# A change to a kernel

A Trainium2 kernel in raw Bass. Each change is traced through the code before it is run; then its result is given, and at the end why.

## The inputs

From the reference program:

~~~python
kernel_name = 'mk_prb_d1_jaxref_r4_9f1a00'
~~~

The reference program's inputs, by name, type and shape:

~~~text
L0_attn_x: float32 [4, 1024, 256]
L0_attn_miu_x: float32 [1, 1, 256]
L0_attn_lambda_: float32 [5, 1, 1, 256]
L0_attn_A_lora: float32 [256, 160]
L0_attn_B_lora: float32 [5, 32, 256]
L0_attn_td_miu: float32 [1, 1, 256]
L0_attn_td_A: float32 [256, 64]
L0_attn_td_B: float32 [64, 256]
L0_attn_u: float32 [4, 64]
L0_attn_Wr: float32 [256, 256]
L0_attn_Wk: float32 [256, 256]
L0_attn_Wv: float32 [256, 256]
L0_attn_Wg: float32 [256, 256]
L0_attn_Wo: float32 [256, 256]
L0_attn_gn_gamma: float32 [256]
L0_attn_gn_beta: float32 [256]
L0_ffn_w_gate: float32 [704, 256]
L0_ffn_w_up: float32 [704, 256]
L0_ffn_w_down: float32 [256, 704]
~~~

## The kernel

This version passes the check below. Parts that the changes do not touch are left out, as marked.

~~~python
from contextlib import ExitStack
import concourse.bass as bass
from concourse import mybir
F32 = mybir.dt.float32
I32 = mybir.dt.int32
U32 = mybir.dt.uint32
ALU = mybir.AluOpType
ACT = mybir.ActivationFunctionType
AX = mybir.AxisListType
P = 128
B, T, C = 4, 1024, 256
L = 128
CHUNKS = T // L
HALVES = C // P
HS = 64
H = C // HS
UNITS = B * H
N = B * L
R_LORA, TD_R, MIXES = 32, 64, 5
I = 704
# ... lines 21 to 28 stand in the diff
GN_EPS = 1e-5 * H
MAGIC = 1.5 * 2.0 ** 22
BELOW = 1.0 - 2.0 ** -24
EXPONENT = 0x7F800000
MIU_X, LAMBDA, TD_MIU, U_BONUS, GAMMA, BETA = 0, 2, 12, 14, 16, 18
VECS = 20
HBS = HALVES * B
DT_AT = {m: 2 * HBS * L - 2 * HBS * L // m for m in LEVELS + [L]}
MASK_AT = {m: L - L // m for m in LEVELS}
class Count:
    def __init__(self):
        self.n, self.base, self.per_step, self.step = 0, 0, 0, 0
# ... lines 41 to 45 left out
        self.n, self.step = 0, step - 1
    def one(self):
        self.n += 1
        return 1
    def total(self):
        return self.step * self.per_step + (self.base + self.n)
def through(step, n=1):
    return step * n + n
def before(step, n=1):
    return step * n
def later(step):
    return not isinstance(step, int) or step > 0
def bcast(ap, n):
    shape = list(ap.shape) + [n]
    return ap.unsqueeze(len(ap.shape)).broadcast_to(shape)
def build(nc, x, vecs, w_lora, b_lora, td_a, td_b, w_proj, w_gu, w_dn, ident, masks, head_ones, out):
    with ExitStack() as ctx:
        def sb(name, shape, dt=F32):
            return ctx.enter_context(nc.sbuf_tensor(name, shape, dt))
        ident_sb = sb("ident_sb", [P, P])
        masks_sb = sb("masks_sb", [P, L], U32)
        vec = sb("vec", [P, VECS])
        wproj = sb("wproj", [P, 5, HALVES, C])
        walora = sb("walora", [P, HALVES, 2 * P])
        wblora = sb("wblora", [P, MIXES, C])
        wtda = sb("wtda", [P, HALVES, P])
# ... lines 72 to 78 stand in the diff
        xn = sb("xn", [P, B, C])
        lnst = sb("lnst", [P, B, 6])
        lns = sb("lns", [P, 4, B])
        xnt = sb("xnt", [P, HALVES * B, L + 1])
        xnt0 = xnt[:, :, 1:L + 1]
        xqt = sb("xqt", [P, HALVES, N])
        xv = sb("xv", [P, B * C])
        xmg = sb("xmg", [P, B * C])
        xq = sb("xq", [P, B * C])
        xsc = sb("xsc", [P, 2, B * C // BLOCK])
# ... lines 89 to 96 left out
        rr = sb("rr", [P, HBS, 2, L])
# ... lines 98 to 101 left out
        att = sb("att", [P, UNITS, L])
        ktok = sb("ktok", [P, HALVES * B, P])
        state = sb("state", [P, HALVES * B, HS])
        vb = sb("vb", [P, B, C])
        yy = sb("yy", [P, B, C])
        gnst = sb("gnst", [P, UNITS, 6])
        gns = sb("gns", [P, 5, UNITS])
# ... lines 109 to 117 stand in the diff
        fo = sb("fo", [P, B, C])
        ot = sb("ot", [P, B, C])
        pair = [ctx.enter_context(nc.psum_tensor(f"pair{n}", [P, 1024], F32)) for n in range(2)]
        ft = ctx.enter_context(nc.psum_tensor("ft", [P, 1024], F32))
        gu = ctx.enter_context(nc.psum_tensor("gu", [P, 1024], F32))
        dn = ft[:, 768:1024]
        def sem(name):
            return ctx.enter_context(nc.semaphore(name))
        s_const, s_raw = sem("s_const"), sem("s_raw")
        s_xl, s_store = sem("s_xl"), sem("s_store")
        s_txn, s_txq, s_lora, s_miu, s_tda, s_wmm = sem("s_txn"), sem("s_txq"), sem("s_lora"), sem("s_miu"), sem("s_tda"), sem("s_wmm")
        s_kmm, s_vmm, s_rmm, s_gmm, s_bonmm = sem("s_kmm"), sem("s_vmm"), sem("s_rmm"), sem("s_gmm"), sem("s_bonmm")
        s_lev, s_tk, s_ymm, s_kv, s_tyn, s_omm = sem("s_lev"), sem("s_tk"), sem("s_ymm"), sem("s_kv"), sem("s_tyn"), sem("s_omm")
# ... lines 131 to 147 stand in the diff
            def load(step):
                if later(step):
                    sp.wait_ge(s_res, before(step))
                    sp.wait_ge(s_xn, before(step))
                sp.dma_start(xl[:], x_v[step]).then_inc(s_xl, 16)
            def store(step):
                sp.wait_ge(s_att, through(step))
                sp.wait_ge(s_fo, through(step, 4))
                sp.dma_start(out_v[step], ot[:]).then_inc(s_store, 16)
            load(0)
            sp.wait_ge(s_clear, 1)
            sp.dma_start(vec[:], vecs).then_inc(s_const, 16)
            sp.dma_start(ident_sb[:], ident).then_inc(s_const, 16)
            sp.dma_start(walora[:, :, 0:MIXES * R_LORA], w_lora.rearrange("(h p) c -> p h c", p=P)).then_inc(s_const, 16)
            for f in range(4):
                sp.dma_start(wblora[R_LORA * f:R_LORA * (f + 1), f, :], b_lora[f]).then_inc(s_const, 16)
            sp.dma_start(wblora[0:R_LORA, 4, :], b_lora[4]).then_inc(s_const, 16)
# ... lines 165 to 172 stand in the diff
            load(2)
            store(0)
            with sp.Fori(2, CHUNKS - 1) as step:
# ... lines 176 to 179 left out
            sp.wait_ge(s_store, 16 * CHUNKS)
        @block.tensor
        def _(pe):
# ... lines 183 to 208 left out
            def gate_up(step, u):
# ... lines 210 to 216 left out
                for part in range(2):
                    for k in range(HALVES):
                        c0 = part * I + hh * HI
# ... lines 220 to 222 left out
            def hidden_transposes(step, b):
                pe.wait_ge(s_hx, before(step, 8) + 2 * b + 2)
                if b == 0:
                    pe.wait_ge(s_xqt, through(step))
                else:
                    pe.wait_ge(s_fo, before(step, 4) + b)
                for t in range(KT):
                    w = P if t < KT - 1 else REST
                    tr = pe.transpose(ft[0:w, t * P:(t + 1) * P], hx[:, b % 2, t * P:t * P + w], ident_sb[:])
                tr.then_inc(s_trh, 1)
# ... lines 233 to 238 left out
            def level(step, n):
# ... lines 240 to 242 left out
                    pe.wait_ge(s_rk, through(step))
                else:
                    pe.wait_ge(s_rup, before(step, 7) + n)
# ... lines 246 to 253 stand in the diff
                    mm = pe.matmul(to[:, hb * P:(hb + 1) * P].rearrange("p (q n m) -> p q n m", q=2, m=m), kk[:, hb, :], odd,
                                   start=True, stop=True)
                mm.then_inc(s_lev, 1)
# ... lines 257 to 264 stand in the diff
                        h, b = hb // B, hb % B
                        for hp in range(2):
                            u, c0 = 2 * hb + hp, h * P + hp * HS
                            pe.matmul(pair[0][:, u * HS:(u + 1) * HS], att[:, u, :], vv[:, b, c0:c0 + HS], start=True, stop=False)
                            mm = pe.matmul(pair[0][:, u * HS:(u + 1) * HS], rr[:, hb, hp, :], state[:, hb, :], start=False, stop=True)
# ... lines 270 to 276 stand in the diff
                    gate_up(prev, 4)
                if mixing:
                    if tail:
# ... lines 280 to 355 left out
                if mixing:
                    pe.wait_ge(s_v, through(step))
                    mix(G_MIX, pair[0])
                    if tail:
                        pe.wait_ge(s_att, through(prev))
                    else:
# ... lines 362 to 374 stand in the diff
                    for hb in range(HBS):
                        mm = pe.matmul(pair[1][:, 2 * hb:2 * hb + 2], rk[:, hb, :], bonus_w[:, hb // B, :], start=True, stop=True)
                    mm.then_inc(s_bonmm, 1)
            def levels(step, more=True):
# ... lines 379 to 387 left out
                hidden_transposes(step, 0)
                gate_up(step, 3)
                level(step, 5)
# ... lines 391 to 416 stand in the diff
            with pe.Fori(2, CHUNKS - 1) as step:
                front(step)
                levels(step)
            front(CHUNKS - 1)
            levels(CHUNKS - 1, more=False)
            front(CHUNKS, mixing=False)
        @block.scalar
        def _(act):
            def head_xnt(step):
                act.wait_ge(s_txn, through(step))
                if later(step):
                    act.wait_ge(s_xx, before(step, 5))
                    act.wait_ge(s_xm, before(step))
                    act.copy(xnt[:, :, 0:1], xnt[:, :, L:L + 1]).then_inc(act_own, act_did.one())
                    act.wait_ge(act_own, act_did.total())
                act.copy(xnt0, pair[1][:].rearrange("p (n t) -> p n t", t=L)).then_inc(s_xnt, 1)
            def head_xqt(step):
                act.wait_ge(s_txq, through(step))
# ... lines 435 to 440 stand in the diff
                    act.wait_ge(s_hm, before(step, 8) + u - 1)
                elif later(step):
                    act.wait_ge(s_hm, before(step, 8))
                act.activation(sg[:, u % 2, :], gu[:, 0:HI], ACT.Silu).then_inc(s_sg, 1)
            def hidden(step, b):
                act.wait_ge(s_trh, before(step, 4) + b + 1)
                if b:
                    act.wait_ge(s_dn, before(step, 4) + b)
                elif later(step):
                    act.wait_ge(s_dn, before(step, 4))
                act.copy(hxt[:, 0:KT - 1, :], ft[:, 0:(KT - 1) * P].rearrange("p (t n) -> p t n", n=P)).then_inc(act_own, act_did.one())
                act.copy(hxt[0:REST, KT - 1, :], ft[0:REST, (KT - 1) * P:KT * P]).then_inc(s_hxt, 1)
            def both(ap):
                return ap.rearrange("p (h n) -> p h n", h=HALVES)
            def front(step, mixing=True, tail=True):
# ... lines 456 to 480 left out
                if mixing:
# ... lines 482 to 487 left out
                    for h in range(HALVES):
                        act.activation(ee[:, h, :], pair[1][:, h * N:(h + 1) * N], ACT.Exp,
                                       bias=vec[:, TD_MIU + h:TD_MIU + h + 1]).then_inc(act_own, act_did.one())
                    act.wait_ge(act_own, act_did.total())
                    act.activation(dt[:, 0:HBS * L], ee[:].rearrange("p h n -> p (h n)"), ACT.Exp, scale=-1.0).then_inc(s_dec, 1)
                if tail:
# ... lines 494 to 496 left out
                    for h in range(HALVES):
                        ins = act.activation(zz[:, h, :], pair[0][:, h * N:(h + 1) * N], ACT.Identity,
                                             bias=vec[:, BETA + h:BETA + h + 1], scale=vec[:, GAMMA + h:GAMMA + h + 1])
# ... lines 500 to 512 left out
                if mixing:
# ... lines 514 to 516 left out
                    for q in range(2):
                        rows = slice(q * HS, q * HS + HS)
                        ins = act.copy(rr[rows, :, q, :], pair[1][rows, :].rearrange("p (n t) -> p n t", t=L))
# ... lines 520 to 532 stand in the diff
                    act.copy(fo[:], xl[:]).then_inc(s_res, 1)
            def levels(step, more=True):
                head_xqt(step)
                silu(step, 0)
                silu(step, 1)
                silu(step, 2)
# ... lines 539 to 570 stand in the diff
            levels(1)
            with act.Fori(2, CHUNKS - 1) as step:
                act_did.next_step(step)
                front(step)
                levels(step)
            act_did.next_step(CHUNKS - 1)
            front(CHUNKS - 1)
            levels(CHUNKS - 1, more=False)
# ... lines 579 to 585 stand in the diff
                v.tensor_scalar(sc[:, 0, :], sc[:, 0, :], 1.0 / 6.0, 1e-12, ALU.mult, ALU.max).then_inc(dve_own, dve_did.one())
                v.wait_ge(dve_own, dve_did.total())
                v.reciprocal(sc[:, 1, :], sc[:, 0, :]).then_inc(dve_own, dve_did.one())
                v.wait_ge(dve_own, dve_did.total())
                v.tensor_tensor(vbuf.rearrange("p (n k) -> p n k", k=BLOCK), blocks, bcast(sc[:, 1, :], BLOCK), ALU.mult).then_inc(dve_own, dve_did.one())
                v.wait_ge(dve_own, dve_did.total())
                v.tensor_scalar(mbuf.bitcast(I32), vbuf.bitcast(I32), EXPONENT, None, ALU.bitwise_and).then_inc(dve_own, dve_did.one())
# ... lines 593 to 608 stand in the diff
                v.wait_ge(dve_own, dve_did.total())
                return v.tensor_scalar(var, var, 1.0 / count, eps, ALU.mult, ALU.add)
            def head_stats(step):
                v.wait_ge(s_xl, through(step, 16))
# ... lines 613 to 635 stand in the diff
                    v.wait_ge(s_lora, before(step))
                for h in range(HALVES):
                    ins = v.scalar_tensor_tensor(xmt[:, h, :].rearrange("p (b t) -> p b t", b=B), dxt[:, h, :].rearrange("p (b t) -> p b t", b=B),
                                                 vec[:, MIU_X + h:MIU_X + h + 1], xnt0[:, h * B:(h + 1) * B, :], ALU.mult, ALU.add)
                    if h == 0:
                        ins.then_inc(dve_own, dve_did.one())
                ins.then_inc(s_xm, 1)
            def stream(step, f, n, src):
                v.wait_ge(s_miu, before(step, 5) + n + 1)
                if n == 0 and later(step):
                    v.wait_ge(s_gmm, before(step))
                for h in range(HALVES):
                    lam = vec[:, LAMBDA + 2 * f + h:LAMBDA + 2 * f + h + 1]
                    ins = v.scalar_tensor_tensor(xx[:, f, h, :], src[:, h * N:(h + 1) * N], lam, dxt[:, h, :], ALU.add, ALU.mult)
                    if h == 0:
                        ins.then_inc(dve_own, dve_did.one())
                ins.then_inc(s_mix, 1)
            def ffn_unit(step, u):
                v.wait_ge(s_sg, before(step, 8) + u + 1)
                v.tensor_tensor(hm[:], gu[:, 512:512 + HI], sg[:, u % 2, :], ALU.mult).then_inc(s_hm, 1)
                v.wait_ge(s_hm, before(step, 8) + u + 1)
                if u >= 2:
# ... lines 658 to 664 stand in the diff
                to = fo if b < B - 1 else ot
                if b == B - 1:
                    v.wait_ge(s_att, through(step))
                v.tensor_tensor(to[:, b, :], dn, to[:, b, :], ALU.add).then_inc(s_fo, 1)
            def rescale_queries(step, n):
                m = LEVELS[n]
                v.wait_ge(s_lev, before(step, 7) + n + 1)
# ... lines 672 to 697 stand in the diff
                mask = mask.unsqueeze(1).broadcast_to([P, UNITS, nb])
                if m > 1:
                    ins = v.copy_predicated(to[:, :, :, 1, :], bcast(mask, m), data)
                else:
                    ins = v.copy_predicated(to[:, :, :, 1, 0], mask, data[:, :, :, 0])
                ins.then_inc(s_msk, 1)
            def front(step, mixing=True, tail=True):
# ... lines 705 to 710 stand in the diff
                    v.wait_ge(s_vb, through(prev))
                    if later(prev):
                        v.wait_ge(s_tyn, before(prev))
                    v.tensor_tensor(yy[:].rearrange("p b (h j) -> p h b j", j=P), pair[0][:].rearrange("p (h b j) -> p h b j", b=B, j=P),
                                    vb[:].rearrange("p b (h j) -> p h b j", j=P), ALU.add).then_inc(s_y, 1)
                    v.wait_ge(s_y, through(prev))
                    for u in range(UNITS):
                        b, h = u // H, u % H
                        v.bn_stats(gnst[:, u, :], yy[:, b, h * HS:(h + 1) * HS]).then_inc(dve_own, dve_did.one())
# ... lines 720 to 726 left out
                    for q in range(2):
                        rows = slice(q * HS, q * HS + HS)
                        kv = pair[1][rows, :].rearrange("p (n j) -> p n j", j=P)[:, :, q * HS:(q + 1) * HS]
                        ins = v.tensor_tensor(state[rows, :, :], kv, state[rows, :, :], ALU.add)
                        if q == 0:
                            ins.then_inc(dve_own, dve_did.one())
                    ins.then_inc(s_state, 1)
                if mixing:
                    stream(step, W_MIX, 0, pair[0])
# ... lines 736 to 760 stand in the diff
                        ins = v.tensor_tensor(dt[:, DT_AT[2 * m]:DT_AT[2 * m] + HBS * L // (2 * m)], two[:, :, 0], two[:, :, 1], ALU.mult)
                        if m < LEVELS[-1]:
                            ins.then_inc(dve_own, dve_did.one())
                            v.wait_ge(dve_own, dve_did.total())
                    ins.then_inc(s_tree, 1)
                    v.wait_ge(s_r, through(step))
                    v.wait_ge(s_k, through(step))
                    if later(step):
                        v.wait_ge(s_bonmm, before(step))
# ... lines 770 to 775 stand in the diff
                v.wait_ge(s_bonmm, through(step))
                if later(step):
                    v.wait_ge(s_vb, before(step))
                v.tensor_copy(bon[:].rearrange("p b (h q) -> p h b q", q=2), pair[1][:, 0:UNITS].rearrange("p (h b q) -> p h b q", b=B, q=2)).then_inc(s_bon, 1)
# ... lines 780 to 790 left out
                keep_level(step, 4)
                if more:
# ... lines 793 to 822 stand in the diff
            front(1)
            levels(1)
# ... lines 825 to 829 left out
            front(CHUNKS - 1)
            levels(CHUNKS - 1, more=False)
            front(CHUNKS, mixing=False)
        @block.gpsimd
# ... lines 834 to 842 stand in the diff
                pool.wait_ge(s_xnt, through(step))
                if later(step):
                    pool.wait_ge(s_xm, before(step))
                    pool.wait_ge(s_mix, before(step, 5))
                pool.tensor_tensor(dxt[:].rearrange("p h (b t) -> p (h b) t", b=B), xnt[:, :, 0:L], xnt0, ALU.subtract).then_inc(s_dx, 1)
            def add_x(step, f, n):
                pool.wait_ge(s_mix, before(step, 5) + n + 1)
                x3 = xx[:, f].rearrange("p h (b t) -> p (h b) t", b=B)
                pool.tensor_tensor(x3, x3, xnt0, ALU.add).then_inc(s_xx, 1)
            def scale_hidden(step, u):
                pool.wait_ge(s_hqn, before(step, 8) + u + 1)
                if u % 2 == 0 and u >= 4:
# ... lines 855 to 863 stand in the diff
                if n:
# ... lines 865 to 874 stand in the diff
                if mixing:
                    shift(step)
                if tail:
                    pool.wait_ge(s_gnvar, through(prev))
# ... lines 879 to 884 stand in the diff
                if tail:
# ... lines 886 to 917 stand in the diff
                    head_rstd(step + 1)
                scale_hidden(step, 3)
                rescale_keys(step, 5)
                rescale_keys(step, 6)
# ... lines 922 to 945 left out
def kernel(**inputs):
# ... lines 947 to 950 left out
    rows = [a["attn_miu_x"].reshape(1, C), a["attn_lambda_"].reshape(MIXES, C), a["attn_td_miu"].reshape(1, C),
# ... lines 952 to 981 left out
~~~

## The check

Each version is built for the chip and then run in the instruction-level simulator with its race detector on. The run must end, and the outputs must be finite and agree with the reference within bounds. A version can fail by a data race, a semaphore race, a deadlock, NaN or inf, wrong values, a read of memory that it has not written, or a refusal by the build. The simulator fills memory that was never written with NaN and refuses most reads of bytes that still belong to an earlier tile.

## Change 1, to the kernel above

~~~diff
--- before.py
+++ after.py
@@ -21,8 +21,12 @@
 BLOCK = 16
 HI = I // 2
 NB = HI // BLOCK
+MASKED = 5
 KT = -(-I // P)
 REST = I - (KT - 1) * P
+PIECE = I
+PIECES = 3 * C * I // P // PIECE
+GU_TILES = 2 * I // P
 LEVELS = [1 << n for n in range(7)]
 W_MIX, K_MIX, V_MIX, R_MIX, G_MIX = range(MIXES)
 LN_EPS = 1e-5
@@ -72,7 +76,8 @@
         wtdb = sb("wtdb", [P, C])
         bonus_w = sb("bonus_w", [P, HALVES, 2])
         expo = sb("expo", [P, UNITS])
-        raw = sb("raw", [P, 12 * HI])
+        wsc = sb("wsc", [P, 2, 2, PIECE // BLOCK])
+        raw = sb("raw", [P, 6 * PIECE])
         wgu = sb("wgu", [P, HALVES, 2 * I])
         wdn = sb("wdn", [P, KT, C])
         xl = sb("xl", [P, B, C])
@@ -109,9 +114,8 @@
         zz = sb("zz", [P, HALVES, N])
         sg = sb("sg", [P, 2, HI])
         hm = sb("hm", [P, HI])
-        hv = sb("hv", [P, HI])
-        hmg = sb("hmg", [P, HI])
-        hq = sb("hq", [P, 2, HI])
+        hv = sb("hv", [P, 2, HI])
+        hmg = sb("hmg", [P, 2, HI])
         hsc = sb("hsc", [P, 2, 2, NB])
         hx = sb("hx", [P, 2, I])
         hxt = sb("hxt", [P, KT, P])
@@ -131,17 +135,24 @@
         s_gu, s_trh, s_dn, s_wt = sem("s_gu"), sem("s_trh"), sem("s_dn"), sem("s_wt")
         s_res, s_xnt, s_lh, s_xqt, s_tdh, s_dec = sem("s_res"), sem("s_xnt"), sem("s_lh"), sem("s_xqt"), sem("s_tdh"), sem("s_dec")
         s_k, s_v, s_r, s_g, s_ktok, s_z0 = sem("s_k"), sem("s_v"), sem("s_r"), sem("s_g"), sem("s_ktok"), sem("s_z0")
-        s_sg, s_hxt, s_wev = sem("s_sg"), sem("s_hxt"), sem("s_wev")
+        s_sg, s_hxt, s_wev, s_keep = sem("s_sg"), sem("s_hxt"), sem("s_wev"), sem("s_keep")
         s_init, s_lnvar, s_xn, s_xm, s_mix, s_tree = sem("s_init"), sem("s_lnvar"), sem("s_xn"), sem("s_xm"), sem("s_mix"), sem("s_tree")
         s_bon, s_rup, s_msk, s_y, s_gnvar, s_state = sem("s_bon"), sem("s_rup"), sem("s_msk"), sem("s_y"), sem("s_gnvar"), sem("s_state")
         s_z, s_xqn, s_att, s_hm, s_hqn, s_fo, s_wq = sem("s_z"), sem("s_xqn"), sem("s_att"), sem("s_hm"), sem("s_hqn"), sem("s_fo"), sem("s_wq")
         s_clear, s_pinit, s_dx, s_xx, s_rk, s_kup, s_vb = sem("s_clear"), sem("s_pinit"), sem("s_dx"), sem("s_xx"), sem("s_rk"), sem("s_kup"), sem("s_vb")
-        s_gnr, s_lnr, s_yn, s_xq, s_hx = sem("s_gnr"), sem("s_lnr"), sem("s_yn"), sem("s_xq"), sem("s_hx")
+        s_lnr, s_yn, s_xq, s_hx, s_wsc = sem("s_lnr"), sem("s_yn"), sem("s_xq"), sem("s_hx"), sem("s_wsc")
         dve_own, act_own, pool_own = sem("dve_own"), sem("act_own"), sem("pool_own")
         dve_did, act_did, pool_did = Count(), Count(), Count()
         x_v = x.rearrange("b (c t) k -> c t b k", t=L)
         out_v = out.rearrange("b (c t) k -> c t b k", t=L)
         CONST_LOADS = 11
+        weight_groups = []
+        for j0 in range(0, GU_TILES, 4):
+            tiles = [(j * C + h * P, P) for j in range(j0, min(j0 + 4, GU_TILES)) for h in range(HALVES)]
+            weight_groups.append((-(-(tiles[-1][0] + P) // PIECE), tiles))
+        for t0 in range(0, KT, 4):
+            tiles = [(4 * PIECE + j * I + t * P, min(P, I - t * P)) for t in range(t0, min(t0 + 4, KT)) for j in range(HALVES)]
+            weight_groups.append((PIECES, tiles))
         block = ctx.enter_context(nc.Block())
         @block.sync
         def _(sp):
@@ -165,8 +176,8 @@
             sp.dma_start(wtda[:, :, 0:TD_R], td_a.rearrange("(h p) c -> p h c", p=P)).then_inc(s_const, 16)
             sp.dma_start(wtdb[0:TD_R, :], td_b).then_inc(s_const, 16)
             sp.dma_start(wproj[:].rearrange("p w h c -> p (w h) c"), w_proj.rearrange("(w p) c -> p w c", p=P)).then_inc(s_const, 16)
-            sp.dma_start(raw[:, 0:8 * HI].rearrange("p (j c) -> p j c", c=C), w_gu.rearrange("(j p) c -> p j c", p=P)).then_inc(s_raw, 16)
-            sp.dma_start(raw[:, 8 * HI:12 * HI].rearrange("p (j c) -> p j c", c=I), w_dn.rearrange("(j p) c -> p j c", p=P)).then_inc(s_raw, 16)
+            sp.dma_start(raw[:, 0:4 * PIECE].rearrange("p (j c) -> p j c", c=C), w_gu.rearrange("(j p) c -> p j c", p=P)).then_inc(s_raw, 16)
+            sp.dma_start(raw[:, 4 * PIECE:6 * PIECE].rearrange("p (j c) -> p j c", c=I), w_dn.rearrange("(j p) c -> p j c", p=P)).then_inc(s_raw, 16)
             sp.dma_start(masks_sb[:], masks).then_inc(s_raw, 16)
             sp.dma_start(bonus_w[:].rearrange("p h c -> p (h c)"), head_ones).then_inc(s_raw, 16)
             load(1)
@@ -246,8 +257,8 @@
                     pe.wait_ge(s_kup, before(step, 7) + n)
                 if n == 1:
                     pe.wait_ge(s_bon, through(step))
-                if n >= 2:
-                    pe.wait_ge(s_msk, before(step, 7) + n - 1)
+                if n >= 2 and n - 2 < MASKED:
+                    pe.wait_ge(s_msk, before(step, MASKED) + n - 1)
                 to = pair[n % 2]
                 for hb in range(HBS):
                     odd = rr[:, hb].rearrange("p q (n two m) -> p q n two m", two=2, m=m)[:, :, :, 1, :]
@@ -257,8 +268,9 @@
             def front(step, mixing=True, tail=True):
                 prev = step - 1
                 if tail:
-                    pe.wait_ge(s_msk, through(prev, 7))
+                    pe.wait_ge(s_keep, through(prev, 2))
                     pe.wait_ge(s_rup, through(prev, 7))
+                    pe.wait_ge(s_kup, through(prev, 7))
                     if later(prev):
                         pe.wait_ge(s_state, before(prev))
                     for hb in range(HBS):
@@ -270,7 +282,6 @@
                     mm.then_inc(s_ymm, 1)
                     if mixing:
                         pe.wait_ge(s_xnt, through(step))
-                    pe.wait_ge(s_kup, through(prev, 7))
                     for hb in range(HBS):
                         t = pe.transpose(pair[1][:, hb * P:(hb + 1) * P], kk[:, hb, :], ident_sb[:])
                     t.then_inc(s_tk, 1)
@@ -362,13 +373,11 @@
                         pe.wait_ge(s_mix, before(step, 5) + 4)
                     pe.wait_ge(s_xx, before(step, 5) + 4)
                     project(pair[1], 2, R_MIX).then_inc(s_rmm, 1)
-                if tail:
-                    hidden_transposes(prev, 3)
-                if mixing:
                     pe.wait_ge(s_mix, before(step, 5) + 5)
                     pe.wait_ge(s_xx, before(step, 5) + 5)
                     project(pair[0], 3, G_MIX).then_inc(s_gmm, 1)
                 if tail:
+                    hidden_transposes(prev, 3)
                     down(prev, 3)
                 if mixing:
                     pe.wait_ge(s_rk, through(step))
@@ -391,26 +400,22 @@
                 down(step, 0)
                 level(step, 6)
                 if more:
-                    pe.wait_ge(s_msk, before(step, 7) + 6)
+                    pe.wait_ge(s_keep, before(step, 2) + 1)
                     head_transposes(step + 1)
                 hidden_transposes(step, 1)
                 down(step, 1)
             pe.wait_ge(s_const, 16 * CONST_LOADS)
             head_transposes(0)
-            tiles = [raw[:, j * C + h * P:j * C + (h + 1) * P] for h in range(HALVES) for j in range(2 * I // P)]
-            tiles += [raw[:, 8 * HI + j * I + t * P:8 * HI + j * I + min((t + 1) * P, I)] for t in range(KT) for j in range(HALVES)]
-            pe.wait_ge(s_wq, 1)
-            pe.wait_ge(s_xnt, 1)
-            for n, src in enumerate(tiles):
-                g, slot = n // 8, n % 8
-                if slot == 0 and g >= 2:
+            front(0, tail=False)
+            for g, (pieces, tiles) in enumerate(weight_groups):
+                pe.wait_ge(s_wsc, pieces)
+                if g >= 2:
                     pe.wait_ge(s_wev, g - 1)
-                w = src.shape[1]
-                t = pe.transpose(pair[g % 2][0:w, slot * P:(slot + 1) * P], src, ident_sb[:])
-                if slot == 7 or n == len(tiles) - 1:
-                    t.then_inc(s_wt, 1)
-            pe.wait_ge(s_wev, -(-len(tiles) // 8))
-            front(0, tail=False)
+                to = ft if g % 2 else gu
+                for slot, (c0, w) in enumerate(tiles):
+                    t = pe.transpose(to[0:w, slot * P:(slot + 1) * P], raw[:, c0:c0 + w], ident_sb[:])
+                t.then_inc(s_wt, 1)
+            pe.wait_ge(s_wev, len(weight_groups))
             levels(0)
             front(1)
             levels(1)
@@ -435,6 +440,27 @@
                 if later(step):
                     act.wait_ge(s_gu, before(step, 8))
                 act.copy(xqt[:], ft[:].rearrange("p (h n) -> p h n", h=HALVES)).then_inc(s_xqt, 1)
+            def head_xn(step):
+                act.wait_ge(s_lnr, through(step))
+                if later(step):
+                    act.wait_ge(s_txn, before(step))
+                    act.wait_ge(s_xqn, before(step))
+                for b in range(B):
+                    ins = act.activation(xn[:, b, :], xl[:, b, :], ACT.Identity, bias=lns[:, 2, b:b + 1], scale=lns[:, 3, b:b + 1])
+                    if b < B - 1:
+                        ins.then_inc(act_own, act_did.one())
+                ins.then_inc(s_xn, 1)
+            def keep_block(step, n):
+                m = LEVELS[n]
+                act.wait_ge(s_msk, through(step, MASKED))
+                act.wait_ge(s_lev, before(step, 7) + n + 1)
+                for pair_of in range(L // (2 * m)):
+                    keys, queries = slice(2 * m * pair_of, 2 * m * pair_of + m), slice(2 * m * pair_of + m, 2 * m * (pair_of + 1))
+                    src = pair[n % 2][keys].rearrange("p (u n m) -> p u n m", u=UNITS, m=m)[:, :, pair_of, :]
+                    ins = act.copy(att[keys, :, queries], src)
+                    if pair_of < L // (2 * m) - 1:
+                        ins.then_inc(act_own, act_did.one())
+                ins.then_inc(s_keep, 1)
             def silu(step, u):
                 act.wait_ge(s_gu, before(step, 8) + u + 1)
                 if u >= 2:
@@ -520,13 +546,13 @@
                         if q == 0:
                             ins.then_inc(act_own, act_did.one())
                     ins.then_inc(s_r, 1)
-                if tail:
-                    hidden(prev, 3)
-                if mixing:
                     act.wait_ge(s_gmm, through(step))
                     if later(step):
                         act.wait_ge(s_z, before(step))
                     act.activation(gg[:], both(pair[0][:]), ACT.Silu).then_inc(s_g, 1)
+                if tail:
+                    hidden(prev, 3)
+                if mixing:
                     act.wait_ge(s_xl, through(step, 16))
                     if later(step):
                         act.wait_ge(s_att, before(step))
@@ -539,32 +565,28 @@
                 hidden(step, 0)
                 silu(step, 3)
                 if more:
+                    head_xn(step + 1)
+                keep_block(step, 5)
+                if more:
                     head_xnt(step + 1)
+                keep_block(step, 6)
                 hidden(step, 1)
             act.wait_ge(s_pinit, 1)
+            head_xn(0)
             act.wait_ge(s_const, 16 * CONST_LOADS)
             head_xnt(0)
-            nj = HALVES * 2 * I // P
-            total = nj + KT * HALVES
-            for g in range(-(-total // 8)):
+            front(0, tail=False)
+            for g, (_, tiles) in enumerate(weight_groups):
                 act.wait_ge(s_wt, g + 1)
-                n = g * 8
-                end = min(n + 8, total)
-                while n < end:
-                    if n < nj:
-                        h, j = n // (nj // 2), n % (nj // 2)
-                        e = min(end, (h + 1) * (nj // 2))
-                        ins = act.copy(wgu[:, h, j * P:(j + e - n) * P], pair[g % 2][:, (n % 8) * P:(n % 8 + e - n) * P])
-                    else:
-                        t, j = (n - nj) // 2, (n - nj) % 2
-                        e = n + 1
-                        w = P if t < KT - 1 else REST
-                        ins = act.copy(wdn[0:w, t, j * P:(j + 1) * P], pair[g % 2][0:w, (n % 8) * P:(n % 8 + 1) * P])
-                    n = e
-                    if n < end:
-                        ins.then_inc(act_own, act_did.one())
-                ins.then_inc(s_wev, 1)
-            front(0, tail=False)
+                src, n = (ft if g % 2 else gu), len(tiles) // 2
+                if 4 * g < GU_TILES:
+                    act.copy(wgu[:, :, 4 * g * P:(4 * g + n) * P].rearrange("p h (j c) -> p j h c", c=P),
+                             src[:, 0:2 * n * P].rearrange("p (j h c) -> p j h c", h=HALVES, c=P)).then_inc(s_wev, 1)
+                elif tiles[-1][1] == P:
+                    act.copy(wdn[:, 0:n, :], src[:, 0:n * C].rearrange("p (t c) -> p t c", c=C)).then_inc(s_wev, 1)
+                else:
+                    act.copy(wdn[:, KT - n:KT - 1, :], src[:, 0:(n - 1) * C].rearrange("p (t c) -> p t c", c=C)).then_inc(act_own, act_did.one())
+                    act.copy(wdn[0:REST, KT - 1, :], src[0:REST, (n - 1) * C:n * C]).then_inc(s_wev, 1)
             levels(0)
             act_did.next_step(1)
             front(1)
@@ -579,7 +601,7 @@
             front(CHUNKS, mixing=False)
         @block.vector
         def _(v):
-            def quantise(src, f, vbuf, mbuf, sc, last):
+            def quantise(src, vbuf, mbuf, sc):
                 blocks = src.rearrange("p (n k) -> p n k", k=BLOCK)
                 v.tensor_reduce(sc[:, 0, :], blocks, AX.X, ALU.max, apply_absolute_value=True).then_inc(dve_own, dve_did.one())
                 v.wait_ge(dve_own, dve_did.total())
@@ -593,16 +615,23 @@
                 v.wait_ge(dve_own, dve_did.total())
                 v.tensor_scalar(mbuf, mbuf, 1.0, MAGIC, ALU.max, ALU.mult).then_inc(dve_own, dve_did.one())
                 v.wait_ge(dve_own, dve_did.total())
-                v.scalar_tensor_tensor(vbuf, vbuf, BELOW, mbuf, ALU.mult, ALU.add).then_inc(dve_own, dve_did.one())
-                v.wait_ge(dve_own, dve_did.total())
-                return v.tensor_tensor(last, vbuf, mbuf, ALU.subtract)
-            def combine(st, o, count, eps):
+                return v.scalar_tensor_tensor(vbuf, vbuf, BELOW, mbuf, ALU.mult, ALU.add)
+            def weight_piece(n):
+                if n == 0:
+                    v.wait_ge(s_raw, 64)
+                if n >= 2:
+                    v.wait_ge(s_wsc, n - 1)
+                if n == 5:
+                    v.wait_ge(s_xq, 1)
+                vbuf, mbuf = (xv[:, 0:PIECE], xmg[:, 0:PIECE]) if n % 2 else (hv[:].rearrange("p u c -> p (u c)"), hmg[:].rearrange("p u c -> p (u c)"))
+                quantise(raw[:, n * PIECE:(n + 1) * PIECE], vbuf, mbuf, wsc[:, n % 2]).then_inc(s_wq, 1)
+            def combine(st, o, count, eps, sign=1):
                 m, var, d = o[:, 0, :], o[:, 1, :], o[:, 2, :]
                 v.tensor_tensor(m, st[:, :, 1], st[:, :, 4], ALU.add).then_inc(dve_own, dve_did.one())
                 v.tensor_tensor(d, st[:, :, 1], st[:, :, 4], ALU.subtract).then_inc(dve_own, dve_did.one())
                 v.tensor_tensor(var, st[:, :, 2], st[:, :, 5], ALU.add).then_inc(dve_own, dve_did.one())
                 v.wait_ge(dve_own, dve_did.total())
-                v.tensor_scalar(m, m, 0.5, None, ALU.mult).then_inc(dve_own, dve_did.one())
+                v.tensor_scalar(m, m, 0.5 * sign, None, ALU.mult).then_inc(dve_own, dve_did.one())
                 v.tensor_tensor(d, d, d, ALU.mult).then_inc(dve_own, dve_did.one())
                 v.wait_ge(dve_own, dve_did.total())
                 v.scalar_tensor_tensor(var, d, count / 4.0, var, ALU.mult, ALU.add).then_inc(dve_own, dve_did.one())
@@ -613,23 +642,14 @@
                 for b in range(B):
                     v.bn_stats(lnst[:, b, :], xl[:, b, :]).then_inc(dve_own, dve_did.one())
                 v.wait_ge(dve_own, dve_did.total())
-                combine(lnst, lns, C, LN_EPS).then_inc(s_lnvar, 1)
-            def head_xn(step):
-                v.wait_ge(s_lnr, through(step))
-                if later(step):
-                    v.wait_ge(s_txn, before(step))
-                    v.wait_ge(s_xqn, before(step))
-                for b in range(B):
-                    ins = v.tensor_scalar(xn[:, b, :], xl[:, b, :], lns[:, 0, b:b + 1], lns[:, 3, b:b + 1], ALU.subtract, ALU.mult)
-                    if b < B - 1:
-                        ins.then_inc(dve_own, dve_did.one())
-                ins.then_inc(s_xn, 1)
+                combine(lnst, lns, C, LN_EPS, sign=-1).then_inc(s_lnvar, 1)
             def head_quant(step):
                 v.wait_ge(s_xn, through(step))
                 if later(step):
-                    v.wait_ge(s_txq, before(step))
                     v.wait_ge(s_xq, before(step))
-                quantise(xn[:].rearrange("p b c -> p (b c)"), B * C, xv[:], xmg[:], xsc, xq[:]).then_inc(s_xqn, 1)
+                else:
+                    v.wait_ge(s_wsc, 4)
+                quantise(xn[:].rearrange("p b c -> p (b c)"), xv[:], xmg[:], xsc).then_inc(s_xqn, 1)
             def shift_mix(step):
                 v.wait_ge(s_dx, through(step))
                 if later(step):
@@ -658,7 +678,9 @@
                     v.wait_ge(s_hx, before(step, 8) + u - 1)
                 elif later(step):
                     v.wait_ge(s_hx, before(step, 8))
-                quantise(hm[:], HI, hv[:], hmg[:], hsc[:, u % 2], hq[:, u % 2, :]).then_inc(s_hqn, 1)
+                else:
+                    v.wait_ge(s_wsc, PIECES)
+                quantise(hm[:], hv[:, u % 2, :], hmg[:, u % 2, :], hsc[:, u % 2]).then_inc(s_hqn, 1)
             def add_down(step, b):
                 v.wait_ge(s_dn, before(step, 4) + b + 1)
                 v.wait_ge(s_res, through(step))
@@ -672,26 +694,20 @@
                 if n:
                     v.wait_ge(s_rup, before(step, 7) + n)
                 over = dt[:, DT_AT[m]:DT_AT[m] + HBS * L // m].rearrange("p (n k two) -> p n k two", n=HBS, two=2)[:, :, :, 0]
-                for q in range(2):
-                    rows = slice(q * HS, q * HS + HS)
-                    r = rr[rows, :, q, :].rearrange("p n (k two m) -> p n k two m", two=2, m=m)[:, :, :, 1, :]
-                    if m > 1:
-                        ins = v.tensor_tensor(r, r, bcast(over[rows], m), ALU.mult)
-                    else:
-                        ins = v.tensor_tensor(r[:, :, :, 0], r[:, :, :, 0], over[rows], ALU.mult)
-                    if q == 0:
-                        ins.then_inc(dve_own, dve_did.one())
-                ins.then_inc(s_rup, 1)
+                r = rr[HS:P, :, 1, :].rearrange("p n (k two m) -> p n k two m", two=2, m=m)[:, :, :, 1, :]
+                if m > 1:
+                    v.tensor_tensor(r, r, bcast(over[HS:P], m), ALU.mult).then_inc(s_rup, 1)
+                else:
+                    v.tensor_tensor(r[:, :, :, 0], r[:, :, :, 0], over[HS:P], ALU.mult).then_inc(s_rup, 1)
             def keep_level(step, n):
                 m = LEVELS[n]
                 nb = L // (2 * m)
                 v.wait_ge(s_pinit, 1)
                 v.wait_ge(s_lev, before(step, 7) + n + 1)
                 if n:
-                    v.wait_ge(s_msk, before(step, 7) + n)
+                    v.wait_ge(s_msk, before(step, MASKED) + n)
                 elif later(step):
                     v.wait_ge(s_ymm, before(step))
-                    v.wait_ge(s_msk, before(step, 7))
                 to = att[:].rearrange("p u (n two m) -> p u n two m", two=2, m=m)
                 data = pair[n % 2][:].rearrange("p (u n m) -> p u n m", u=UNITS, m=m)
                 mask = masks_sb[:, MASK_AT[m]:MASK_AT[m] + nb]
@@ -705,6 +721,9 @@
                 prev = step - 1
                 if mixing:
                     shift_mix(step)
+                if not tail:
+                    weight_piece(0)
+                    weight_piece(1)
                 if tail:
                     add_down(prev, 1)
                     v.wait_ge(s_ymm, through(prev))
@@ -736,25 +755,33 @@
                     stream(step, K_MIX, 1, pair[1])
                 if tail:
                     ffn_unit(prev, 5)
+                else:
+                    weight_piece(2)
                 if mixing:
                     stream(step, V_MIX, 2, pair[1])
+                    if not tail:
+                        weight_piece(3)
                     head_quant(step)
                 if tail:
                     v.wait_ge(s_z0, through(prev))
                     v.tensor_tensor(zz[:], zz[:], gg[:], ALU.mult).then_inc(s_z, 1)
                     add_down(prev, 2)
+                if mixing:
+                    stream(step, R_MIX, 3, pair[1])
+                if tail:
                     ffn_unit(prev, 6)
-                if mixing:
-                    stream(step, R_MIX, 3, pair[1])
-                if tail:
                     v.wait_ge(s_omm, through(prev))
                     v.wait_ge(s_fo, before(prev, 4) + 3)
                     if later(prev):
                         v.wait_ge(s_store, before(prev, 16))
                     v.tensor_tensor(ot[:], pair[1][:].rearrange("p (b c) -> p b c", b=B), fo[:], ALU.add).then_inc(s_att, 1)
+                if mixing:
+                    if not tail:
+                        weight_piece(4)
+                    stream(step, G_MIX, 4, pair[0])
+                if tail:
                     ffn_unit(prev, 7)
                 if mixing:
-                    stream(step, G_MIX, 4, pair[0])
                     v.wait_ge(s_dec, through(step))
                     for m in LEVELS:
                         two = dt[:, DT_AT[m]:DT_AT[m] + HBS * L // m].rearrange("p (n two) -> p n two", two=2)
@@ -770,6 +797,8 @@
                     v.tensor_tensor(rk[:], pair[1][:].rearrange("p (n t) -> p n t", t=L), kk[:], ALU.mult).then_inc(s_rk, 1)
                 if tail:
                     add_down(prev, 3)
+                else:
+                    weight_piece(5)
             def levels(step, more=True):
                 v.wait_ge(s_tree, through(step))
                 rescale_queries(step, 0)
@@ -793,30 +822,14 @@
                     head_stats(step + 1)
                 ffn_unit(step, 3)
                 rescale_queries(step, 5)
-                keep_level(step, 5)
                 add_down(step, 0)
-                if more:
-                    head_xn(step + 1)
                 rescale_queries(step, 6)
-                keep_level(step, 6)
             v.wait_ge(s_pinit, 1)
             head_stats(0)
             v.wait_ge(s_const, 16 * CONST_LOADS)
-            head_xn(0)
             v.wait_ge(s_raw, 64)
             for h in range(HALVES):
                 v.tensor_scalar(bonus_w[:, h, :], bonus_w[:, h, :], vec[:, U_BONUS + h:U_BONUS + h + 1], None, ALU.mult).then_inc(dve_own, dve_did.one())
-            for n in range(12):
-                piece = raw[:, n * HI:(n + 1) * HI]
-                v.wait_ge(dve_own, dve_did.total())
-                quantise(piece, HI, hv[:], hmg[:], hsc[:, 0], hq[:, 0, :]).then_inc(dve_own, dve_did.one())
-                v.wait_ge(dve_own, dve_did.total())
-                ins = v.tensor_tensor(piece.rearrange("p (n k) -> p n k", k=BLOCK), hq[:, 0, :].rearrange("p (n k) -> p n k", k=BLOCK),
-                                      bcast(hsc[:, 0, 0, :], BLOCK), ALU.mult)
-                if n < 11:
-                    ins.then_inc(dve_own, dve_did.one())
-            ins.then_inc(s_wq, 1)
-            v.wait_ge(s_wq, 1)
             front(0, tail=False)
             levels(0)
             dve_did.next_step(1)
@@ -834,9 +847,15 @@
         def _(pool):
             def head_rstd(step):
                 pool.wait_ge(s_lnvar, through(step))
-                pool.tensor_tensor(lns[:, 3, :], lns[:, 1, :], expo[:, 0:B], ALU.pow).then_inc(s_lnr, 1)
+                pool.tensor_tensor(lns[:, 3, :], lns[:, 1, :], expo[:, 0:B], ALU.pow).then_inc(pool_own, pool_did.one())
+                pool.wait_ge(pool_own, pool_did.total())
+                pool.tensor_tensor(lns[:, 2, :], lns[:, 0, :], lns[:, 3, :], ALU.mult).then_inc(s_lnr, 1)
             def head_scale(step):
                 pool.wait_ge(s_xqn, through(step))
+                if later(step):
+                    pool.wait_ge(s_txq, before(step))
+                pool.tensor_tensor(xq[:], xv[:], xmg[:], ALU.subtract).then_inc(pool_own, pool_did.one())
+                pool.wait_ge(pool_own, pool_did.total())
                 q3 = xq[:].rearrange("p (n k) -> p n k", k=BLOCK)
                 pool.tensor_tensor(q3, q3, bcast(xsc[:, 0, :], BLOCK), ALU.mult).then_inc(s_xq, 1)
             def shift(step):
@@ -855,9 +874,19 @@
                     pool.wait_ge(s_trh, before(step, 4) + u // 2 - 1)
                 elif u % 2 == 0 and later(step):
                     pool.wait_ge(s_trh, before(step, 4))
-                c0 = (u % 2) * HI
-                pool.tensor_tensor(hx[:, (u // 2) % 2, c0:c0 + HI].rearrange("p (n k) -> p n k", k=BLOCK),
-                                   hq[:, u % 2, :].rearrange("p (n k) -> p n k", k=BLOCK), bcast(hsc[:, u % 2, 0, :], BLOCK), ALU.mult).then_inc(s_hx, 1)
+                to = hx[:, (u // 2) % 2, (u % 2) * HI:(u % 2 + 1) * HI]
+                pool.tensor_tensor(to, hv[:, u % 2, :], hmg[:, u % 2, :], ALU.subtract).then_inc(pool_own, pool_did.one())
+                pool.wait_ge(pool_own, pool_did.total())
+                to = to.rearrange("p (n k) -> p n k", k=BLOCK)
+                pool.tensor_tensor(to, to, bcast(hsc[:, u % 2, 0, :], BLOCK), ALU.mult).then_inc(s_hx, 1)
+            def scale_weights(n):
+                pool.wait_ge(s_wq, n + 1)
+                piece = raw[:, n * PIECE:(n + 1) * PIECE]
+                vbuf, mbuf = (xv[:, 0:PIECE], xmg[:, 0:PIECE]) if n % 2 else (hv[:].rearrange("p u c -> p (u c)"), hmg[:].rearrange("p u c -> p (u c)"))
+                pool.tensor_tensor(piece, vbuf, mbuf, ALU.subtract).then_inc(pool_own, pool_did.one())
+                pool.wait_ge(pool_own, pool_did.total())
+                blocks = piece.rearrange("p (n k) -> p n k", k=BLOCK)
+                pool.tensor_tensor(blocks, blocks, bcast(wsc[:, n % 2, 0, :], BLOCK), ALU.mult).then_inc(s_wsc, 1)
             def rescale_keys(step, n):
                 m = LEVELS[n]
                 pool.wait_ge(s_lev, before(step, 7) + n + 1)
@@ -865,10 +894,14 @@
                     pool.wait_ge(s_kup, before(step, 7) + n)
                 over = dt[:, DT_AT[m]:DT_AT[m] + HBS * L // m].rearrange("p (n two) -> p n two", two=2)[:, :, 1]
                 k = kk[:].rearrange("p b (n two m) -> p (b n) two m", two=2, m=m)[:, :, 0, :]
+                before_r = dt[0:HS, DT_AT[m]:DT_AT[m] + HBS * L // m].rearrange("p (n k two) -> p n k two", n=HBS, two=2)[:, :, :, 0]
+                r = rr[0:HS, :, 0, :].rearrange("p n (k two m) -> p n k two m", two=2, m=m)[:, :, :, 1, :]
                 if m > 1:
-                    pool.tensor_tensor(k, k, bcast(over, m), ALU.mult).then_inc(s_kup, 1)
-                else:
-                    pool.tensor_tensor(k[:, :, 0], k[:, :, 0], over, ALU.mult).then_inc(s_kup, 1)
+                    pool.tensor_tensor(k, k, bcast(over, m), ALU.mult).then_inc(pool_own, pool_did.one())
+                    pool.tensor_tensor(r, r, bcast(before_r, m), ALU.mult).then_inc(s_kup, 1)
+                else:
+                    pool.tensor_tensor(k[:, :, 0], k[:, :, 0], over, ALU.mult).then_inc(pool_own, pool_did.one())
+                    pool.tensor_tensor(r[:, :, :, 0], r[:, :, :, 0], before_r, ALU.mult).then_inc(s_kup, 1)
             def front(step, mixing=True, tail=True):
                 prev = step - 1
                 y3 = yy[:].rearrange("p b (h j) -> p (b h) j", j=HS)
@@ -879,6 +912,9 @@
                     pool.tensor_tensor(gns[:, 3, :], gns[:, 1, :], expo[:], ALU.pow).then_inc(pool_own, pool_did.one())
                     pool.tensor_tensor(y3, y3, bcast(gns[:, 0, :], HS), ALU.subtract).then_inc(pool_own, pool_did.one())
                     scale_hidden(prev, 4)
+                else:
+                    scale_weights(0)
+                    scale_weights(1)
                 if mixing:
                     add_x(step, W_MIX, 0)
                     add_x(step, K_MIX, 1)
@@ -886,32 +922,40 @@
                     pool.wait_ge(pool_own, pool_did.total())
                     pool.tensor_tensor(y3, y3, bcast(gns[:, 3, :], HS), ALU.mult).then_inc(s_yn, 1)
                     scale_hidden(prev, 5)
+                else:
+                    scale_weights(2)
                 if mixing:
                     add_x(step, V_MIX, 2)
+                    if not tail:
+                        scale_weights(3)
                     head_scale(step)
+                if mixing:
+                    add_x(step, R_MIX, 3)
                 if tail:
                     scale_hidden(prev, 6)
-                if mixing:
-                    add_x(step, R_MIX, 3)
+                else:
+                    scale_weights(4)
+                if mixing:
+                    add_x(step, G_MIX, 4)
                 if tail:
                     scale_hidden(prev, 7)
-                if mixing:
-                    add_x(step, G_MIX, 4)
+                else:
+                    scale_weights(5)
             def levels(step, more=True):
                 pool.wait_ge(s_tree, through(step))
                 pool.wait_ge(s_rk, through(step))
                 rescale_keys(step, 0)
+                rescale_keys(step, 1)
+                scale_hidden(step, 0)
+                rescale_keys(step, 2)
+                scale_hidden(step, 1)
+                rescale_keys(step, 3)
                 pool.wait_ge(s_v, through(step))
                 pool.wait_ge(s_bon, through(step))
                 if later(step):
                     pool.wait_ge(s_y, before(step))
                 pool.tensor_tensor(vb[:].rearrange("p b (h j) -> p (b h) j", j=HS), vv[:].rearrange("p b (h j) -> p (b h) j", j=HS),
                                    bcast(bon[:].rearrange("p b h -> p (b h)"), HS), ALU.mult).then_inc(s_vb, 1)
-                rescale_keys(step, 1)
-                scale_hidden(step, 0)
-                rescale_keys(step, 2)
-                scale_hidden(step, 1)
-                rescale_keys(step, 3)
                 scale_hidden(step, 2)
                 rescale_keys(step, 4)
                 if more:
~~~

### Trace

1. The diff, hunk by hunk.
 - Constants: `MASKED`, `PIECE`=704, `PIECES`, `GU_TILES`.
 - Buffers: `wsc` is new, `raw` keeps its size, `hv`/`hmg` gain two slots, `hq` goes.
 - Semaphores: `s_keep` and `s_wsc` arrive, `s_gnr` leaves; `weight_groups` is built.
 - Sync: raw loads are renamed by `PIECE`.
 - Tensor: `s_msk` waits use 5 per step, `s_keep` guards the tail and `head_transposes`, the `s_kup` wait moves ahead of `s_ymm`, G precedes `hidden_transposes(prev, 3)`, and weight transposes use `gu`/`ft` after `front(0)`.
 - Scalar: new `head_xn` and `keep_block`, G Silu before `hidden(prev, 3)`, regrouped weight copies.
 - Vector: `quantise` drops its subtract, `weight_piece` is new, `combine` gets a sign, half of `rescale_queries` goes, and streams and FFN units are reordered.
 - Pool: `lns` row 2, subtracts, `scale_weights`, the `rr` half, and a later `vb`.

2. Weight geometry. `GU_TILES` = 1408/128 = 11 and `PIECES` = 3*256*704/128/704 = 6. `w_gu` fills 11*256 = 2816 = 4*704 columns and `w_dn` 2*704, so raw holds 4224, equal to 12*352. Groups 0 to 2 hold 8, 8 and 6 tiles, end at columns 1024, 2048 and 2816, and so need 2, 3 and 4 pieces. `KT`=6 and `REST`=64 give groups of 8 and 4 tiles, needing 6. For group 4, n=2: `wdn[:, 4:5, :]` takes columns 0:256 and `wdn[0:64, 5, :]` takes 256:512, which are slots 2 and 3. For group 2, n=3, `wgu` columns 1024:1408 take 768 columns ordered (j h c), as the tile list emits. Every index agrees.

3. Does a weight piece overwrite a buffer still in use? Even n use `hv`/`hmg`, odd n `xv`/`xmg[:, 0:704]`. Piece 2 waits `s_wsc`>=1, piece 3 >=2, piece 4 >=3, piece 5 >=4 and `s_xq`>=1. `head_quant(0)` waits `s_wsc`>=4, so piece 3 has left `xv`. `head_quant(1)` waits only `s_xq`>=1, reached before piece 5; however Vector has by then passed `v.wait_ge(s_wsc, PIECES)` in `ffn_unit(0, 0)`, so pool's read of piece 5 is over. `wsc` slots follow the same waits.

4. Does `front(0)` hang? Vector: shift_mix, pieces 0, 1, streams W, K, piece 2, V, piece 3, head_quant, R, piece 4, G, tree, rk, piece 5. Pool: shift, scales 0, 1, add W, K, scale 2, add V, scale 3, head_scale, add R, scale 4, add G, scale 5. Each pool wait is met by an earlier Vector item, and each `s_wsc` wait by an earlier pool item. PE and Scalar reach the weight groups after their own `front(0)`, and piece 5 does not depend on them. No cycle shows.

5. Do the groups collide in PSUM? Group g>=2 waits `s_wev`>=g-1, releasing the same tensor: group 2 needs group 0 copied, group 4 needs group 2. `levels(0)` follows `s_wev`>=5. In the printed lines `ft` carries hidden transposes, `dn` and what `head_xqt`, which opens `levels`, copies. The PE lines that write what `head_xqt` copies are left out. Since `down(prev, 3)` still writes `ft` late in `front`, nothing printed puts them ahead of the groups.

6. PE lost its early `s_xnt` wait. Its first mixing input depends on `s_xm`, behind `s_dx`, behind pool's `s_xnt` wait. `bonus_w`, once covered by `s_wq`, is written by Vector before `s_rk`, which PE awaits before `s_bonmm`. Both stay ordered.

7. `keep_block`. Level 5: m=32, two pairs, keys 0:32 and 64:96, queries 32:64 and 96:128. Level 6: keys 0:64, queries 64:128. `src` views 1024 as (16, L/(2m), m), the layout the level matmul writes, with keys on partitions, as the y matmul's `att[:, u, :]` contraction demands. Partition starts are 0 and 64. The values equal the masked copies.

8. Ordering of `att` and the pairs. PE level 5 waits `s_msk` +4, level 6 +5; both lie within five increments. `s_keep` +1 frees `pair[1]` for `head_transposes`; `s_keep` through 2 precedes the y matmul. Vector's next level 0 waits `s_ymm`, itself behind `s_keep` and hence the Scalar copies and `s_msk`. The removed own-`s_msk` wait is thereby covered.

9. Scalar in `levels`: silu 3, `head_xn`, keep 5, `head_xnt`, keep 6. `head_xn(step+1)` needs pool's `head_rstd`, after Vector's `head_stats`; neither needs later Scalar work. PE runs level 5, down 0, level 6, then waits `s_keep` +1. Level 6 needs `s_kup` and `s_rup` +6, behind unit 3, whose silu is issued already. The chain ends.

10. Is `lns` overwritten while Scalar reads rows 2 and 3? `head_stats(step+1)` waits `s_xl`; that load waited for `s_xn` of the earlier step. Closed. Sign: row 0 is -mean, row 2 is -mean*rstd, so `scale*x+bias` is right. `xn` rewrites wait both `s_txn` and `s_xqn`.

11. `rr` is now shared. Pool takes rows 0:64 of half 0, Vector rows 64:128 of half 1; these are the written rows. Pool starts after `s_rk`, and Vector passed `s_r` before that. Each level's `s_kup` comes from the second pool multiply; does it cover the k multiply? The Trainium skill's GPSIMD page says each core begins the next instruction only after its share, and completion needs all eight, so the earlier one is done. k and r are disjoint. PE takes `s_kup` 7 before y.

12. Pool's two-step operations, `xq`, `hx`, `raw` and `lns`, each wait `pool_own` between the two steps, which the cross-core warning asks for. `xq` waits `s_txq`; `hx` waits `s_trh`; `hv` slots are reused only after `s_hx` u-1. All operands are SBUF, which pool may access.

13. Reordered tail: Vector does stream R, unit 6, att, stream G, unit 7; pool add R, scale 6, add G, scale 7; PE projects G before `hidden_transposes(prev, 3)`; Scalar does Silu G before `hidden(prev, 3)`. These agree. The PE places of `gate_up` 6 and 7 and of the R mix are left out. `vb` moved after `rescale_keys(3)`; `s_bon` needs no pool work, and y waits `s_vb`.

14. Space: `hq` frees 2816 bytes, `hv` and `hmg` add 2816, `wsc` adds 704; growth is small. Semaphores rise by one.

15. Forecast: no fault follows from the printed lines. The riskiest new access is `head_quant(1)` writing `xv` after piece 5, closed by `v.wait_ge(s_wsc, PIECES)` in `ffn_unit`. The remaining doubt is the unprinted PE order in the tail.

Verdict before the run: it passes the check (chance of passing: 80 in 100).

### Result

The version passed the check.

## Why change 1 passed

A near version failed with a data race:

~~~text
RaceCondition: Serialization hazard (Pool instruction with Q7 core 0 reading SBUF partitions 64-79 then Pool instruction with Q7 core 4 reading SBUF partitions 64-79): the earlier instruction is Pool instruction #40 and engine Pool is only synchronized with Pool instructions through #39 when the current instruction issues; two Q7 cores both reading, or both writing, the same 16 SBUF partitions at the same time can corrupt data and hang the Pool engine (seen on trn2 hardware). Make the Pool engine wait for the earlier instruction's completion before it issues the current one.
Earlier instruction:
[cut]
~~~

From that version to this one:

~~~diff
--- before.py
+++ after.py
@@ -695,9 +695,9 @@
                     v.wait_ge(s_rup, before(step, 7) + n)
                 over = dt[:, DT_AT[m]:DT_AT[m] + HBS * L // m].rearrange("p (n k two) -> p n k two", n=HBS, two=2)[:, :, :, 0]
-                r = rr[0:HS, :, 0, :].rearrange("p n (k two m) -> p n k two m", two=2, m=m)[:, :, :, 1, :]
+                r = rr[HS:P, :, 1, :].rearrange("p n (k two m) -> p n k two m", two=2, m=m)[:, :, :, 1, :]
                 if m > 1:
-                    v.tensor_tensor(r, r, bcast(over[0:HS], m), ALU.mult).then_inc(s_rup, 1)
-                else:
-                    v.tensor_tensor(r[:, :, :, 0], r[:, :, :, 0], over[0:HS], ALU.mult).then_inc(s_rup, 1)
+                    v.tensor_tensor(r, r, bcast(over[HS:P], m), ALU.mult).then_inc(s_rup, 1)
+                else:
+                    v.tensor_tensor(r[:, :, :, 0], r[:, :, :, 0], over[HS:P], ALU.mult).then_inc(s_rup, 1)
             def keep_level(step, n):
                 m = LEVELS[n]
@@ -895,13 +895,11 @@
                 over = dt[:, DT_AT[m]:DT_AT[m] + HBS * L // m].rearrange("p (n two) -> p n two", two=2)[:, :, 1]
                 k = kk[:].rearrange("p b (n two m) -> p (b n) two m", two=2, m=m)[:, :, 0, :]
-                before_r = dt[HS:P, DT_AT[m]:DT_AT[m] + HBS * L // m].rearrange("p (n k two) -> p n k two", n=HBS, two=2)[:, :, :, 0]
-                r = rr[HS:P, :, 1, :].rearrange("p n (k two m) -> p n k two m", two=2, m=m)[:, :, :, 1, :]
+                before_r = dt[0:HS, DT_AT[m]:DT_AT[m] + HBS * L // m].rearrange("p (n k two) -> p n k two", n=HBS, two=2)[:, :, :, 0]
+                r = rr[0:HS, :, 0, :].rearrange("p n (k two m) -> p n k two m", two=2, m=m)[:, :, :, 1, :]
                 if m > 1:
                     pool.tensor_tensor(k, k, bcast(over, m), ALU.mult).then_inc(pool_own, pool_did.one())
-                    pool.wait_ge(pool_own, pool_did.total())
                     pool.tensor_tensor(r, r, bcast(before_r, m), ALU.mult).then_inc(s_kup, 1)
                 else:
                     pool.tensor_tensor(k[:, :, 0], k[:, :, 0], over, ALU.mult).then_inc(pool_own, pool_did.one())
-                    pool.wait_ge(pool_own, pool_did.total())
                     pool.tensor_tensor(r[:, :, :, 0], r[:, :, :, 0], before_r, ALU.mult).then_inc(s_kup, 1)
             def front(step, mixing=True, tail=True):
~~~

The place most likely to break was the new second multiply in `rescale_keys`. It uses half of the partitions, and the next Pool instruction often does not wait for it. After `rescale_keys(step, 1)` comes `scale_hidden(step, 0)`, which waits for `s_hqn` and, for some units, `s_trh`, but never for `s_kup`.

The line that keeps it right is `r = rr[0:HS, :, 0, :]`, with `before_r = dt[0:HS, ...]`. The operands start at partition 0, so Q7 core k serves the same 16 partitions as in the full 128-partition instructions around it, and no two cores share a group.

The near version used `rr[HS:P, :, 1, :]`. Cores count from the operand's start, so core 0 read partitions 64-79, which core 4 reads in a full instruction. The message names that order, core 0 first. A `pool_own` wait stood before the half multiply, but nothing general stood after it. The pair is likely this multiply and the subtract of `scale_hidden(step, 0)`; the message does not name it.

The deciding rule, two cores reading one 16-partition group without a wait, comes from the message. Vector took the upper half instead, which is legal there: both of its SBUF inputs start at partition 64.

On a chip. No chip run of this version is shown, and a pass in the simulator leaves that open.

The trace in hindsight. Step 11 came nearest: it checked disjoint bytes, the shared `s_kup` and core order, but never asked which core serves which partitions when an operand starts away from 0. Step 15 named `xv` in `head_quant(1)` as the riskiest access; the core map of the half multiply was the closer one.

Step 13 is false in "`s_bon` needs no pool work": the R projection waits for `s_xx` +4, which Pool's `add_x` raises. That work is issued in `front`, before `levels`, so its conclusion stands.

Three smaller statements are also false, without changing a conclusion. Step 3 says that `head_quant(1)` waits only for `s_xq`; it also waits for `s_xn`. Step 4 says that each Pool wait is met by an earlier Vector item; `shift` waits for `s_xnt`, which Scalar raises. Step 12 says that the cross-core warning asks for the `pool_own` waits; that warning is about partitions which a different core wrote, and both instructions of each pair there cover all 128 partitions from 0, so each core reads back its own share.

The pass settles for the simulator the doubts resting on left-out lines: in step 5 the transposes into `ft` that `head_xqt` copies, in step 13 the places of `gate_up` 6 and 7 and of the R mix.

To carry over. When a Pool instruction is given only part of the partitions, check where its operands start: a start other than 0 moves the Q7 cores, so neighbouring Pool instructions on the same partitions need a wait on its completion.
